# A change to a kernel

A Trainium2 kernel in Tile for eight cores. Each change is traced through the code before it is run; then its result is given, and at the end why.

## The inputs

From the reference program:

~~~python
kernel_name = 'mk_seq_preln_d1_jaxref_r4_0dbe1c'
_drawn_inputs = setup_float32
def setup_float32(seed: int=0):
    np.random.seed(seed)
    _w = jnp.asarray
    def _L0_attn_setup():
        import jax, jax.numpy as jnp
        import numpy as np
        import math
        D_MODEL = 256
        NUM_HEADS = 16
        HEAD = D_MODEL // NUM_HEADS
        EPS = 1e-05
        def _layernorm(x, w, b):
            mean = jnp.mean(x, axis=-1, keepdims=True)
            var = jnp.var(x, axis=-1, keepdims=True)
            return (x - mean) * w / jnp.sqrt(var + EPS) + b
        key = jax.random.key(0)
        ks = jax.random.split(key, 5)
        x = jax.random.normal(ks[0], (2, 512, D_MODEL), dtype=jnp.float32)
        wq = jax.random.uniform(ks[1], (NUM_HEADS, D_MODEL, HEAD), dtype=jnp.float32) * 0.02
        wk = jax.random.uniform(ks[2], (NUM_HEADS, D_MODEL, HEAD), dtype=jnp.float32) * 0.02
        wv = jax.random.uniform(ks[3], (NUM_HEADS, D_MODEL, HEAD), dtype=jnp.float32) * 0.02
        wo = jax.random.uniform(ks[4], (D_MODEL, D_MODEL), dtype=jnp.float32) * 0.02
        ln_w = jnp.ones((D_MODEL,), dtype=jnp.float32)
        ln_b = jnp.zeros((D_MODEL,), dtype=jnp.float32)
        return {'x': x, 'ln_w': ln_w, 'ln_b': ln_b, 'wq': wq, 'wk': wk, 'wv': wv, 'wo': wo}
    _L0_attn_in = _L0_attn_setup()
    def _L0_ffn_setup():
        import jax, jax.numpy as jnp
        import numpy as np
        B, T, E, C, H, G = (2, 512, 8, 256, 512, 16)
        key = jax.random.key(0)
        ks = jax.random.split(key, 7)
        return {'hidden_states': jax.random.normal(ks[0], (B, T, C), jnp.float32), 'w_red': jax.random.normal(ks[1], (C, G), jnp.float32) * 0.02, 'wg': jax.random.normal(ks[2], (E, G), jnp.float32), 'W1': jax.random.normal(ks[3], (E, C, H), jnp.float32) * 0.02, 'b1': jax.random.normal(ks[4], (E, H), jnp.float32) * 0.02, 'W2': jax.random.normal(ks[5], (E, H, C), jnp.float32) * 0.02, 'b2': jax.random.normal(ks[6], (E, C), jnp.float32) * 0.02}
    _L0_ffn_in = _L0_ffn_setup()
    _d = {'L0_attn_x': _L0_attn_in['x'], 'L0_attn_ln_w': _L0_attn_in['ln_w'], 'L0_attn_ln_b': _L0_attn_in['ln_b'], 'L0_attn_wq': _L0_attn_in['wq'], 'L0_attn_wk': _L0_attn_in['wk'], 'L0_attn_wv': _L0_attn_in['wv'], 'L0_attn_wo': _L0_attn_in['wo'], 'L0_ffn_w_red': _L0_ffn_in['w_red'], 'L0_ffn_wg': _L0_ffn_in['wg'], 'L0_ffn_W1': _L0_ffn_in['W1'], 'L0_ffn_b1': _L0_ffn_in['b1'], 'L0_ffn_W2': _L0_ffn_in['W2'], 'L0_ffn_b2': _L0_ffn_in['b2']}
    _x0 = _d['L0_attn_x']
    _d['L0_attn_x'] = jax.random.normal(jax.random.fold_in(jax.random.key(0), 1), (8, 1024, 256), dtype=_x0.dtype)
    del _x0
    return _d
def setup_float32(seed=0):
    import zlib
    import numpy as np
    out = dict(_drawn_inputs(seed))
    spreads = {'L0_attn_ln_w': (1.0, 0.6), 'L0_attn_ln_b': (0.0, 0.404)}
    factors = {'L0_attn_wq': 8.0,
     'L0_attn_wk': 8.0,
     'L0_attn_wv': 8.0,
     'L0_attn_wo': 8.0,
     'L0_ffn_w_red': 7.83,
     'L0_ffn_wg': 7.818,
     'L0_ffn_W1': 7.767,
     'L0_ffn_b1': 64.0,
     'L0_ffn_W2': 7.547,
     'L0_ffn_b2': 200.0}
    for name, (base, spread) in spreads.items():
        noise = np.random.default_rng([zlib.crc32(name.encode()), seed]).standard_normal(out[name].shape)
        drawn = base * np.exp(spread * noise) if base else spread * noise
        out[name] = jnp.asarray(drawn.astype(out[name].dtype))
    for name, factor in factors.items():
        out[name] = (out[name] * factor).astype(out[name].dtype)
    return out
def setup_inputs():
    return {k: jnp.asarray(v).astype(jnp.bfloat16) for k, v in setup_float32(0).items()}
~~~

## The kernel

This version passes the check below.

~~~python
import ml_dtypes
import numpy as np
from concourse import mybir
from concourse.replica_groups import PhysicalAddress, get_dma_mask_from_physical, logical_to_physical_core_id
F32 = mybir.dt.float32
BF = mybir.dt.bfloat16
U32 = mybir.dt.uint32
I32 = mybir.dt.int32
U16 = mybir.dt.uint16
ACT = mybir.ActivationFunctionType
ALU = mybir.AluOpType
AX = mybir.AxisListType
ENG = mybir.EngineType
NT = 8
SHIFT = 55.0
PAHEAD = 3.5
EARLY = [0, 1, 2, 3]
RL_MIN, RL_MAX = 1e-35, 1e30
SENDS = [[0, 1], [2, 3], [4, 5], [6], [7]]
def input_shard_spec():
    return {"L0_attn_x": (("core_a", "core_b", "hbm"), None, None)}
def _consts():
    c = np.zeros((128, 418), np.float32)
    c[:, 0:128] = np.eye(128)
    c[:, 160:192] = 8.0
    c[:, 224:256] = 8.0
    for t in range(128):
        c[t, 256 + (127 - t) // 4] = 16.0 ** ((127 - t) % 4)
    c[0, 288:416] = 1.0
    for p in range(128):
        c[p, 416 + (p // 16) % 2] = 0.25
    return c.astype(ml_dtypes.bfloat16)
def kernel(tc, ins, outs):
    nc = tc.nc
    x = ins["L0_attn_x"]
    out = outs[0]
    ctab = nc.inline_tensor(_consts(), name="ctab")
    with (
        tc.sbuf_pool(name="const", bufs=1) as cp,
        tc.sbuf_pool(name="work", bufs=5) as wp,
        tc.sbuf_pool(name="prob", bufs=16) as pp,
        tc.psum_pool(name="ps_s", bufs=3) as pss,
        tc.psum_pool(name="ps_x", bufs=2) as psx,
    ):
        fixed = tc.manual_schedule(engines={ENG.PE, ENG.Activation, ENG.SP, ENG.DVE, ENG.Pool})
        fixed.__enter__()
        nc.scalar.preload_act_table_set("natural_log_exp_and_others")
        x_sb = cp.tile([128, NT, 256], BF, name="x_sb")
        xr = x[0].rearrange("(i p) c -> p i c", p=128)
        ct = cp.tile([128, 418], BF, name="ct")
        lnw = cp.tile([128, 2], BF, name="lnw")
        lnb = cp.tile([128, 2], BF, name="lnb")
        wq = cp.tile([128, 2, 16, 16], BF, name="wq")
        wk = cp.tile([128, 2, 16, 16], BF, name="wk")
        wv = cp.tile([128, 2, 16, 16], BF, name="wv")
        wo = cp.tile([128, 2, 256], BF, name="wo")
        wred = cp.tile([128, 2, 16], BF, name="wred")
        wg = cp.tile([8, 16], BF, name="wg")
        w1s = cp.tile([128, 4, 4, 512], BF, name="w1s")
        w2s = cp.tile([128, 8, 4, 256], BF, name="w2s")
        b1s = cp.tile([128, 4, 512], BF, name="b1s")
        b2s = cp.tile([128, 4, 256], BF, name="b2s")
        ident, base8, cst, e1 = ct[:, 0:128], ct[:, 128:256], ct[:, 256:288], ct[:, 288:416]
        def load_heads(dst, src, kc):
            nc.sync.dma_start(out=dst[:, kc], in_=src[:, kc * 128:kc * 128 + 128, :].rearrange("h c e -> c h e"))
        nc.sync.dma_start(out=x_sb[:, 0:4, :], in_=xr[:, 0:4, :])
        nc.sync.dma_start(out=ct[:], in_=ctab[:, :])
        load_heads(wk, ins["L0_attn_wk"], 0)
        load_heads(wk, ins["L0_attn_wk"], 1)
        nc.sync.dma_start(out=lnw[:], in_=ins["L0_attn_ln_w"].rearrange("(k c) -> c k", c=128))
        nc.sync.dma_start(out=lnb[:], in_=ins["L0_attn_ln_b"].rearrange("(k c) -> c k", c=128))
        load_heads(wq, ins["L0_attn_wq"], 0)
        load_heads(wq, ins["L0_attn_wq"], 1)
        load_heads(wv, ins["L0_attn_wv"], 0)
        load_heads(wv, ins["L0_attn_wv"], 1)
        nc.sync.dma_start(out=x_sb[:, 4:8, :], in_=xr[:, 4:8, :])
        nc.sync.dma_start(out=wred[:], in_=ins["L0_ffn_w_red"].rearrange("(k c) g -> c k g", c=128))
        nc.sync.dma_start(out=wg[:], in_=ins["L0_ffn_wg"][:, :])
        nc.sync.dma_start(out=wo[:], in_=ins["L0_attn_wo"].rearrange("(k c) d -> c k d", c=128))
        nc.gpsimd.memset(b1s[:], 0.0)
        for g in range(2):
            nc.sync.dma_start(out=b1s[32 * g:32 * g + 1], in_=ins["L0_ffn_b1"][4 * g:4 * g + 4, :].unsqueeze(0))
        for g in range(4):
            ps = slice(32 * g, 32 * g + 32)
            e0, kk = 4 * (g % 2), g // 2
            for s in range(4):
                r0 = 64 * s + 32 * kk
                nc.sync.dma_start(out=w1s[ps, s], in_=ins["L0_ffn_W1"][e0:e0 + 4, r0:r0 + 32, :].rearrange("e q n -> q e n"))
        nc.gpsimd.memset(b2s[:], 0.0)
        for g in range(2):
            nc.sync.dma_start(out=b2s[32 * g:32 * g + 1], in_=ins["L0_ffn_b2"][4 * g:4 * g + 4, :].unsqueeze(0))
        for g in range(4):
            ps = slice(32 * g, 32 * g + 32)
            e0, kk = 4 * (g % 2), g // 2
            for s in range(8):
                r0 = 64 * s + 32 * kk
                nc.sync.dma_start(out=w2s[ps, s], in_=ins["L0_ffn_W2"][e0:e0 + 4, r0:r0 + 32, :].rearrange("e q n -> q e n"))
        mhalf = cp.tile([128, 2], F32, name="mhalf")
        nc.gpsimd.memset(mhalf[:], -0.5)
        rls = cp.tile([128, NT, 16], F32, name="rls")
        okay = cp.tile([128, NT * 16], F32, name="okay")
        bad = cp.tile([128, 2], BF, name="bad")
        ones = cp.tile([128, 16], BF, name="ones")
        nc.gpsimd.memset(ones[:], 1.0)
        flag = cp.tile([16, 4], F32, name="flag")
        flags = cp.tile([16, 8, 4], F32, name="flags")
        fsum = cp.tile([1, 1], F32, name="fsum")
        fint = cp.tile([1, 1], I32, name="fint")
        zeros = cp.tile([128, 272], BF, name="zeros")
        nc.vector.memset(zeros[:], 0.0)
        va = cp.tile([128, NT, 16, 17], BF, name="va")
        nc.gpsimd.memset(va[:, :, :, 16:17], 1.0)
        zT = [[cp.tile([128, 2, 128], BF, name=f"zT{a}{b}") for b in range(2)] for a in range(2)]
        gT = [[cp.tile([128, 4, 128], BF, name=f"gT{a}{b}") for b in range(2)] for a in range(2)]
        for a in range(2):
            for b in range(2):
                o = slice(64 - 64 * b, 128 - 64 * b)
                nc.gpsimd.memset(zT[a][b][o], 0.0)
                nc.gpsimd.memset(gT[a][b][o], 0.0)
        st = cp.tile([128, NT, 6], F32, name="st")
        mv = cp.tile([128, NT, 2], F32, name="mv")
        ab = cp.tile([128, 2, NT], F32, name="ab")
        rr = cp.tile([128, 2, NT], F32, name="rr")
        r1p = cp.tile([128, NT], F32, name="r1p")
        m1 = cp.tile([128, NT], F32, name="m1")
        xn = cp.tile([128, NT, 256], BF, name="xn")
        yT = cp.tile([128, 2, NT * 128], BF, name="yT")
        qT = cp.tile([128, 4, NT * 128], BF, name="qT")
        kT = cp.tile([128, 2, NT * 128], BF, name="kT")
        lnwf = cp.tile([128, 2], F32, name="lnwf")
        lnbf = cp.tile([128, 2], F32, name="lnbf")
        msk = cp.tile([128, 2], F32, name="msk")
        ghl = cp.tile([128, 2, 16], BF, name="ghl")
        tags = cp.tile([128, NT, 32], U16, name="tags")
        l8 = cp.tile([128, NT, 8], F32, name="l8")
        score = cp.tile([128, NT], F32, name="score")
        x1 = cp.tile([128, NT, 256], F32, name="x1")
        at = cp.tile([128, NT, 256], BF, name="at")
        hs = cp.tile([128, NT, 512], F32, name="hs")
        gs = cp.tile([128, NT, 512], BF, name="gs")
        res = cp.tile([128, NT, 256], BF, name="res")
        every = [cp.tile([128, 8, len(g), 256], BF, name=f"every{a}") for a, g in enumerate(SENDS)]
        def stats(t0, n):
            for i in range(t0, t0 + n):
                nc.vector.bn_stats(st[:, i, :], x_sb[:, i, :])
            for i in range(t0, t0 + n):
                nc.vector.bn_aggr(mv[:, i, :], st[:, i, :])
        def stats_end(t0, n):
            ts = slice(t0, t0 + n)
            nc.vector.tensor_scalar_add(ab[:, 0, ts], mv[:, ts, 1], 1e-5)
            nc.vector.tensor_scalar(ab[:, 1, ts], mv[:, ts, 1], 1.0 + 1e-5, 1e-10, ALU.mult, ALU.add)
        def xnorm(i):
            nc.vector.tensor_scalar(xn[:, i, :], x_sb[:, i, :], mv[:, i, 0:1], rr[:, 1, i:i + 1], ALU.subtract, ALU.mult)
        def base(t0, n):
            ts = slice(t0, t0 + n)
            nc.gpsimd.tensor_scalar_add(r1p[:, ts], rr[:, 0, ts], 1.0)
            nc.gpsimd.tensor_mul(m1[:, ts], mv[:, ts, 0], rr[:, 0, ts])
            for i in range(t0, t0 + n):
                nc.gpsimd.tensor_scalar(x1[:, i, :], x_sb[:, i, :], r1p[:, i:i + 1], m1[:, i:i + 1], ALU.mult, ALU.subtract)
        use_s = [False]
        def ptile(shape, dt, name):
            if use_s[0]:
                return pss.tile(shape, dt, name=name, tag="s")
            return psx.tile(shape, dt, name=name, tag="x")
        def seg(pe, first=True, evac=None, busy=0.0, lat=0.0, cond=None, total=None, act=None, late=None, pool=None):
            return dict(pe=pe, first=first, evac=evac, busy=busy, lat=lat, cond=cond, act=act, late=late, pool=pool, total=pe if total is None else total)
        def copy(dst, src, late):
            if late and tail[0]:
                nc.scalar.copy(dst, src)
            else:
                nc.vector.tensor_copy(dst, src)
        tail = [False]
        def proj(i):
            cs = slice(i * 128, i * 128 + 128)
            if i > 3:
                yield seg(0, evac=0.26, cond=lambda: i in lndone)
                xnorm(i)
            yield seg(0.14, evac=0.51)
            tp = ptile([128, 2, 128], BF, "tp")
            for kc in range(2):
                nc.tensor.transpose(tp[:, kc, :], xn[:, i, kc * 128:(kc + 1) * 128], ident)
            for kc in range(2):
                nc.vector.tensor_scalar(yT[:, kc, cs], tp[:, kc, :], lnwf[:, kc:kc + 1], lnbf[:, kc:kc + 1], ALU.mult, ALU.add)
            for w, kind in ((wk, 0), (wq, 1)):
                yield seg(0.28, evac=0.33 if kind == 0 else 0.6)
                p = ptile([128, 2, 128], F32, "pj")
                for c in range(2):
                    for kc in range(2):
                        nc.tensor.matmul(p[:, c, :], w[:, kc, 8 * c:8 * c + 8, :].rearrange("p a b -> p (a b)"), yT[:, kc, cs], start=kc == 0, stop=kc == 1)
                if kind == 0:
                    nc.vector.tensor_copy(kT[:, :, cs], p[:])
                else:
                    nc.vector.tensor_mul(
                        qT[:, :, cs].rearrange("p (c a) t -> p c a t", a=2),
                        p[:].unsqueeze(2).to_broadcast([128, 2, 2, 128]),
                        msk[:].unsqueeze(1).unsqueeze(3).to_broadcast([128, 2, 2, 128]))
            qready[i] = True
            yield seg(0.28, evac=0.33)
            p = ptile([128, 256], F32, "pv")
            for kc in range(2):
                nc.tensor.matmul(p[:], yT[:, kc, cs], wv[:, kc].rearrange("p a b -> p (a b)"), start=kc == 0, stop=kc == 1)
            nc.vector.tensor_copy(va[:, i, :, 0:16], p[:].rearrange("p (h e) -> p h e", h=16))
        def gate_weights():
            identf = cp.tile([128, 128], F32, name="identf")
            nc.gpsimd.tensor_copy(identf[:], ident)
            wgf = cp.tile([8, 16], F32, name="wgf")
            wgsq = cp.tile([8, 16], F32, name="wgsq")
            ss = cp.tile([8, 2], F32, name="ss")
            rn = cp.tile([8, 1], F32, name="rn")
            wgn = cp.tile([8, 16], F32, name="wgn")
            wredf = cp.tile([128, 2, 16], F32, name="wredf")
            yield seg(0, evac=0.8)
            nc.vector.tensor_copy(wgf[:], wg[:])
            nc.vector.tensor_mul(wgsq[:], wgf[:], wgf[:])
            nc.vector.reduce_sum(ss[:, 0:1], wgsq[:], axis=AX.X)
            nc.vector.tensor_scalar_max(ss[:, 1:2], ss[:, 0:1], 1e-8)
            nc.vector.tensor_copy(wredf[:], wred[:])
            yield seg(0, pool=0.55)
            nc.gpsimd.tensor_tensor(rn[:], ss[:, 1:2], mhalf[0:8, 0:1], ALU.pow)
            yield seg(0, evac=0.15)
            nc.vector.tensor_scalar_mul(wgn[:], wgf[:], rn[:])
            yield seg(0.6, evac=0.45)
            gps = ptile([16, 512], F32, "gps")
            for kc in range(2):
                nc.tensor.transpose(gps[:, kc * 128:128 + kc * 128], wredf[:, kc, :], identf[:])
            nc.tensor.transpose(gps[:, 256:264], wgn[:], identf[0:8, 0:8])
            wT = cp.tile([16, 264], F32, name="wT")
            nc.vector.tensor_copy(wT[:], gps[:, 0:264])
            yield seg(0.3, evac=0.2)
            gp2 = ptile([128, 2, 8], F32, "gp2")
            for kc in range(2):
                nc.tensor.matmul(gp2[:, kc, :], wT[:, kc * 128:128 + kc * 128], wT[:, 256:264], start=True, stop=True)
            nc.vector.tensor_copy(ghl[:, :, 0:8], gp2[:])
            nc.vector.tensor_sub(ghl[:, :, 8:16], gp2[:], ghl[:, :, 0:8])
            gdone.append(1)
        gdone = []
        qready = {}
        diag_done = [False]
        lndone = set()
        def divide(i, acc):
            av = acc[:].rearrange("p (h e) -> p h e", e=17)
            rl = rls[:, i]
            nc.vector.reciprocal(rl, av[:, :, 16])
            nc.vector.tensor_mul(at[:, i, :].rearrange("p (h e) -> p h e", h=16), av[:, :, 0:16], rl.unsqueeze(2).to_broadcast([128, 16, 16]))
        hdone = set()
        odone = set()
        sent = set()
        def post(i):
            last = i == NT - 1
            yield seg(0.14, evac=0.2, late=(0, 0.27))
            tp = ptile([128, 2, 128], BF, "tpa")
            for kc in range(2):
                nc.tensor.transpose(tp[:, kc, :], at[:, i, kc * 128:(kc + 1) * 128], ident)
            aT = wp.tile([128, 2, 128], BF, name="aT")
            copy(aT[:], tp[:], True)
            yield seg(0.28, evac=0.34, busy=0.87)
            ow = ptile([128, 256], F32, "ow")
            for kc in range(2):
                nc.tensor.matmul(ow[:], aT[:, kc, :], wo[:, kc, :], start=kc == 0, stop=kc == 1)
            nc.vector.tensor_add(x1[:, i, :], ow[:], x1[:, i, :])
            st2 = wp.tile([128, 6], F32, name="st2")
            mv2 = wp.tile([128, 2], F32, name="mv2")
            nc.vector.bn_stats(st2[:], x1[:, i, :])
            nc.vector.bn_aggr(mv2[:], st2[:])
            rs = wp.tile([128, 4], F32, name="rs")
            nc.vector.tensor_scalar_add(rs[:, 0:1], mv2[:, 1:2], 1e-5)
            yield seg(0, pool=0.55)
            nc.gpsimd.tensor_tensor(rs[:, 1:2], rs[:, 0:1], mhalf[:, 0:1], ALU.pow)
            if last:
                lndone.add("last")
            yield seg(0, evac=0.33)
            z = wp.tile([128, 256], BF, name="z")
            nc.vector.tensor_scalar(z[:], x1[:, i, :], mv2[:, 0:1], rs[:, 1:2], ALU.subtract, ALU.mult)
            yield seg(0.14, evac=0.4, late=(0.2, 0.27), cond=lambda: i < 2 or i - 2 in hdone)
            ze, zo = zT[i % 2]
            tp2 = ptile([128, 2, 128], BF, "tpz")
            for kc in range(2):
                nc.tensor.transpose(tp2[:, kc, :], z[:, kc * 128:(kc + 1) * 128], ident)
            nc.vector.tensor_copy(ze[0:64], tp2[0:64])
            copy(zo[64:128], tp2[64:128], True)
            yield seg(0.15, evac=0.65, busy=0.2, cond=lambda: len(gdone) > 0)
            lg = ptile([128, 8], F32, "lg")
            for n in range(8):
                kc, b, p = n // 4, n // 2 % 2, n % 2
                nc.tensor.matmul(lg[:], (ze, zo)[b][:, kc, :], ghl[:, kc, 8 * p:8 * p + 8], start=n == 0, stop=n == 7)
            mx = wp.tile([128, 8], F32, name="mx")
            ix = wp.tile([128, 8], U32, name="ix")
            nc.vector.max_with_indices(mx[:], ix[:], lg[:])
            tb = wp.tile([128, 128], BF, name="tb")
            nc.vector.tensor_scalar(l8[:, i], lg[:], mx[:, 0:1], None, ALU.subtract)
            nc.vector.tensor_tensor(tb[:], base8, ix[:, 0:1].to_broadcast([128, 128]), ALU.add)
            yield seg(0.03, evac=0.1)
            tg = ptile([128, 32], F32, "tg")
            nc.tensor.matmul(tg[:], tb[:], cst, start=True, stop=True)
            nc.vector.tensor_copy(tags[:, i, :], tg[:])
            yield seg(0.55, total=1.4)
            h = ptile([128, 512], F32, "h")
            nc.tensor.matmul_sparse(h[:], e1, tags[:, i, :], b1s[:], start=True, stop=False)
            nc.tensor.matmul_sparse(h[:], ze[:, 0, :], tags[:, i, :], w1s[:, 0], start=False, stop=False)
            yield seg(0.55, first=False)
            nc.tensor.matmul_sparse(h[:], zo[:, 0, :], tags[:, i, :], w1s[:, 1], start=False, stop=False)
            nc.tensor.matmul_sparse(h[:], ze[:, 1, :], tags[:, i, :], w1s[:, 2], start=False, stop=False)
            yield seg(0.28, first=False, evac=0.6, late=(0, 0.52))
            nc.tensor.matmul_sparse(h[:], zo[:, 1, :], tags[:, i, :], w1s[:, 3], start=False, stop=True)
            if tail[0]:
                nc.scalar.activation(gs[:, i, :], h[:], ACT.Gelu)
                push(second(i), T["act"] + 0.2, i + 0.6 if i < NT - 1 else -5)
            else:
                nc.vector.tensor_copy(hs[:, i, :], h[:])
                waiting.append(i)
            hdone.add(i)
            if tail[0]:
                yield seg(0, act=0.11)
                e8 = wp.tile([128, 8], F32, name="e8")
                se = wp.tile([128, 1], F32, name="se")
                nc.scalar.activation(e8[:], l8[:, i], ACT.Tanh, scale=0.5)
                yield seg(0, evac=0.95)
                nc.vector.tensor_scalar(e8[:], e8[:], -1.0, 1.0, ALU.mult, ALU.add)
                nc.vector.reciprocal(e8[:], e8[:])
                nc.vector.reduce_sum(se[:], e8[:], axis=AX.X)
                nc.vector.tensor_scalar(se[:], se[:], 2.0, -8.0, ALU.mult, ALU.add)
                nc.vector.reciprocal(score[:, i:i + 1], se[:])
                scored.add(i)
        def scores(grp):
            t0, n = grp[0], len(grp)
            assert list(grp) == list(range(t0, t0 + n))
            ts = slice(t0, t0 + n)
            e = wp.tile([128, n, 8], F32, name=f"e{n}")
            se = wp.tile([128, n], F32, name=f"se{n}")
            nc.scalar.activation(e[:], l8[:, ts], ACT.Exp)
            T["act"] += 0.12
            yield seg(0, evac=0.35)
            nc.vector.reduce_sum(se[:], e[:], axis=AX.X)
            nc.vector.reciprocal(score[:, ts], se[:])
            scored.update(grp)
        scored = set()
        waiting = []
        def gelus():
            if waiting:
                push(scores(sorted(waiting)), T["act"] + 0.2, 3)
            nc.scalar.preload_act_table_set("gelu_and_others")
            T["act"] = max(T["act"], T["pe"] - 0.3 if tail[0] else T["pe"]) + 1.3
            for i in waiting:
                nc.scalar.activation(gs[:, i, :], hs[:, i, :], ACT.Gelu)
                T["act"] += 0.52
                push(second(i), T["act"] + 0.2, i + 0.6)
            waiting.clear()
            if not tail[0]:
                nc.scalar.preload_act_table_set("natural_log_exp_and_others")
                T["act"] += 1.3
        def second(i):
            yield seg(0.28, evac=0.67, late=(0.33, 0.52), cond=lambda: i < 2 or i - 2 in odone)
            ge, go = gT[i % 2]
            tp = ptile([128, 4, 128], BF, "tpg")
            for s in range(4):
                nc.tensor.transpose(tp[:, s, :], gs[:, i, s * 128:(s + 1) * 128], ident)
            nc.vector.tensor_copy(ge[0:64], tp[0:64])
            copy(go[64:128], tp[64:128], True)
            yield seg(0.42, total=1.3)
            o = ptile([128, 256], F32, "o")
            nc.tensor.matmul_sparse(o[:], e1, tags[:, i, :], b2s[:], start=True, stop=False)
            for s in range(8):
                nc.tensor.matmul_sparse(o[:], gT[i % 2][s % 2][:, s // 2, :], tags[:, i, :], w2s[:, s], start=False, stop=s == 7)
                if s == 1 or s == 4:
                    yield seg(0.42, first=False, evac=None if s == 1 else 0.4, cond=lambda: i in scored)
            nc.vector.scalar_tensor_tensor(res[:, i, :], o[:], score[:, i:i + 1], x1[:, i, :], ALU.mult, ALU.add)
            odone.add(i)
            if not {"last", "guard"} <= lndone:
                yield seg(0, evac=0.0, cond=lambda: {"last", "guard"} <= lndone)
            for gi, grp in enumerate(SENDS):
                if gi not in sent and set(grp) <= odone:
                    sent.add(gi)
                    send(gi)
        link = []
        def guard():
            yield seg(0, evac=0.75)
            rv = rls[:].rearrange("p i h -> p (i h)")
            nc.vector.tensor_scalar(okay[:], rv, RL_MIN, None, ALU.is_ge)
            nc.vector.scalar_tensor_tensor(okay[:], rv, RL_MAX, okay[:], ALU.is_le, ALU.mult)
            nc.vector.tensor_reduce(bad[:, 0:1], okay[:], op=ALU.min, axis=AX.X)
            nc.vector.tensor_scalar(bad[:, 1:2], bad[:, 0:1], -1.0, 1.0, ALU.mult, ALU.add)
            yield seg(0.05, evac=0.1)
            fp = ptile([16, 4], F32, "fp")
            nc.tensor.matmul(fp[:], ones[:], bad[:, 1:2].to_broadcast([128, 4]), start=True, stop=True)
            nc.vector.tensor_copy(flag[:], fp[:])
            lndone.add("guard")
        def peer(arm, r):
            chip = arm.logical - arm.logical % 8
            return PhysicalAddress.from_phys(logical_to_physical_core_id(chip + r, arm.node_id_4), node_id=arm.node_id_4)
        def send(gi):
            grp = SENDS[gi]
            t0, n = grp[0], len(grp)
            if not link:
                cm = tc.collective(replica_groups=[list(range(8))], shared_outs=[ev[:] for ev in every] + [flags[:]], sems=len(SENDS) + 1)
                link.extend([cm, cm.__enter__()])
                inc = link[1].remote_dma_broadcast_einops(flags[:], flag[:], remote_sem=link[1].sems[len(SENDS)], repeat="R p f -> S p R f")
                link[1].wait_inc(link[1].sems[len(SENDS)], inc, acquire=[flags[:]])
            cc = link[1]
            ev = every[gi]
            for arm in tc.SwitchCoreId([ENG.Pool, ENG.SP], n=512):
                me, root = arm.logical % 8, peer(arm, 0)
                if me != 0:
                    cc.remote_dma(
                        ev[:, me].rearrange("p a c -> p (a c)"), res[:, t0:t0 + n].rearrange("p a c -> p (a c)"), remote_sem=cc.sems[gi],
                        pid=root.pnc, routing_id=root.rid, dma_engine_mask=get_dma_mask_from_physical(arm.pa.phys, root.phys))
                else:
                    total = sum(bin(get_dma_mask_from_physical(peer(arm, r).phys, root.phys)).count("1") for r in range(1, 8))
                    cc.wait_inc(cc.sems[gi], total, acquire=[ev[:]])
                    nc.sync.dma_start(out=out[0, t0 * 128:(t0 + n) * 128, :].rearrange("(a p) c -> p a c", p=128), in_=res[:, t0:t0 + n])
                    for a in range(n):
                        ts = slice((t0 + a) * 128, (t0 + a + 1) * 128)
                        nc.sync.dma_start(out=out[1:8, ts, :].rearrange("r p c -> p r c"), in_=ev[:, 1:8, a])
            if len(sent) == len(SENDS):
                link[0].__exit__(None, None, None)
                nc.vector.reduce_sum(fsum[:], flags[0:1].rearrange("p r f -> p (r f)"), axis=AX.X)
                nc.vector.tensor_copy(fint[:], fsum[:])
        T = dict(pe=0.0, act=0.0, dve=0.0, pool=0.0)
        x_free = [0.0, 0.0]
        s_free = [0.0, 0.0, 0.0]
        queue = []
        SEM = 0.2
        class Item:
            pass
        def advance(e):
            try:
                e.desc = next(e.gen)
            except StopIteration:
                if e in queue:
                    queue.remove(e)
                e.desc = None
        def push(gen, ready, prio):
            e = Item()
            e.gen, e.ready, e.bank, e.prio, e.desc = gen, ready, None, prio, None
            queue.append(e)
            queue.sort(key=lambda a: a.prio)
            advance(e)
            return e
        def options(e, allow_s):
            d = e.desc
            if d["cond"] is not None and not d["cond"]():
                return None
            if d["pe"] == 0:
                return max(e.ready - 0.2, 0.0), None
            if not d["first"]:
                return e.ready, e.bank
            m = 0 if x_free[0] <= x_free[1] else 1
            k = min(range(3), key=lambda a: s_free[a])
            if not allow_s or x_free[m] <= max(T["pe"], e.ready) or x_free[m] <= s_free[k]:
                return max(e.ready, x_free[m]), ("x", m)
            return max(e.ready, s_free[k]), ("s", k)
        def set_free(bank, t):
            (x_free if bank[0] == "x" else s_free)[bank[1]] = t
        def emit(e, start, bank):
            d = e.desc
            if d["pool"] is not None:
                T["pool"] = max(T["pool"], e.ready) + d["pool"]
                e.ready = T["pool"] + SEM
                advance(e)
                return
            if d["act"] is not None:
                T["act"] = max(T["act"], e.ready) + d["act"]
                e.ready = T["act"] + SEM
                advance(e)
                return
            if d["pe"] > 0:
                e.bank = bank
                use_s[0] = bank[0] == "s"
                T["pe"] = max(T["pe"], start) + d["pe"]
                done = T["pe"]
            else:
                done = max(start, 0.0)
            if d["late"] is not None and tail[0]:
                td, ta = d["late"]
                end = 0.0
                if td > 0:
                    T["dve"] = max(T["dve"], done + SEM) + td
                    end = T["dve"]
                if ta > 0:
                    T["act"] = max(T["act"], done + SEM) + ta
                    end = max(end, T["act"])
                set_free(bank, end + SEM)
                e.ready = end + SEM
            elif d["evac"] is not None:
                s0 = max(T["dve"], done + (SEM if d["pe"] > 0 else 0.0))
                T["dve"] = s0 + d["evac"] + d["busy"]
                if d["pe"] > 0:
                    set_free(bank, s0 + d["evac"] + SEM)
                e.ready = s0 + d["evac"] + d["busy"] + d["lat"] + SEM
            else:
                e.ready = done
                set_free(bank, 1e9)
            advance(e)
        def finish(e):
            while e.desc is not None:
                o = options(e, True)
                if o is None:
                    for f in list(queue):
                        if f.desc["pe"] == 0 and options(f, True) is not None:
                            emit(f, *options(f, True))
                    o = options(e, True)
                emit(e, *o)
            return e.ready
        def fill_once(limit, allow_s):
            best = None
            for e in list(queue):
                o = options(e, allow_s)
                if o is None:
                    continue
                start, bank = o
                d = e.desc
                if d["pool"] is not None:
                    if e.ready <= T["pe"] + 0.25:
                        emit(e, start, None)
                        return True
                    continue
                if d["act"] is not None:
                    if e.ready <= T["act"] + 0.05:
                        emit(e, start, None)
                        return True
                    continue
                if d["pe"] == 0:
                    if start <= T["dve"] + 0.1 and start <= T["pe"] + 0.5:
                        emit(e, start, None)
                        return True
                    continue
                end = max(T["pe"], start) + d["pe"]
                if end > limit:
                    continue
                if bank[0] == "s" and d["first"]:
                    if d["evac"] is None or max(T["dve"], end + SEM) + d["evac"] + SEM > limit:
                        continue
                if start <= T["pe"] + 0.02:
                    emit(e, start, bank)
                    return True
                if best is None or start < best[1]:
                    best = (e, start, bank)
            if best is not None:
                return best
            return False
        warm = pss.tile([128, 512], F32, name="warm", tag="s")
        for _ in range(14):
            nc.tensor.matmul(warm[:, 0:272], zeros[:, 0:128], zeros[:], start=True, stop=True)
        stats(0, 4)
        stats_end(0, 4)
        nc.scalar.activation(rr[:, :, 0:4], ab[:, :, 0:4], ACT.Ln)
        nc.scalar.activation(rr[:, :, 0:4], rr[:, :, 0:4], ACT.Exp, scale=-0.5)
        for i in range(4):
            xnorm(i)
        nc.vector.tensor_copy(lnwf[:], lnw[:])
        nc.vector.tensor_copy(lnbf[:], lnb[:])
        nc.vector.tensor_copy(msk[:], ct[:, 416:418])
        lndone.update(range(4))
        use_s[0] = True
        p0 = proj(0)
        next(p0)
        next(p0)
        use_s[0] = False
        p1 = proj(1)
        next(p1)
        next(p1)
        use_s[0] = True
        next(p0)
        d0 = next(p0)
        use_s[0] = False
        def mark(t0, n):
            for i in range(t0, t0 + n):
                yield seg(0, evac=0.54)
                stats(i, 1)
            yield seg(0, evac=0.15)
            stats_end(t0, n)
            yield seg(0, act=0.35)
            nc.scalar.activation(rr[:, :, t0:t0 + n], ab[:, :, t0:t0 + n], ACT.Ln)
            nc.scalar.activation(rr[:, :, t0:t0 + n], rr[:, :, t0:t0 + n], ACT.Exp, scale=-0.5)
            lndone.update(range(t0, t0 + n))
        T["pe"] = T["dve"] = 0.0
        projs = {}
        for k, (g, d) in enumerate(((p0, d0), (p1, seg(0.28, evac=0.33)))):
            e = Item()
            e.gen, e.ready, e.bank, e.desc, e.prio = g, 0.0, None, d, -8 - k
            queue.append(e)
            projs[k] = e
        for i in range(2, NT):
            projs[i] = push(proj(i), 0.0, i - PAHEAD)
        push(mark(4, 4), 3.5, 0.2)
        push(gate_weights(), 9.0, 0.8)
        units = []
        for i in range(NT):
            order = [i] + list(range(i))
            for n, tb in enumerate(order):
                units.append((i, tb, n == 0, n == len(order) - 1))
        accs = {}
        pend = []
        def qk(u):
            i, tb, first, last = units[u]
            reserve()
            sps = ahead[0]
            ahead.clear()
            for j in range(4):
                for g in range(4):
                    gr = slice(32 * g, 32 * g + 32)
                    nc.tensor.matmul(sps[g // 2][:, g % 2, j, :], kT[gr, j // 2, tb * 128:(tb + 1) * 128], qT[gr, j, i * 128:(i + 1) * 128], start=True, stop=True)
            return sps
        burst = [None]
        def pv_wanted():
            if not pend:
                return False
            i = pend[0][0]
            if burst[0] is not None or len(pend) >= 6:
                return True
            mine = [a for a in pend if a[0] == i]
            return any(a[3] for a in mine) or (i == NT - 1 and len(mine) >= 4)
        def pv_start():
            e = projs[pend[0][0]]
            r = max(pend[0][4], e.ready)
            if burst[0] is None:
                return max(r, min(x_free))
            return r
        def pv():
            i, tb, Ps, last, ready = pend.pop(0)
            T["pe"] = max(T["pe"], ready, finish(projs[i]))
            if i not in accs:
                acc = psx.tile([128, 272], F32, name="acc", tag="x")
                nc.tensor.matmul(acc[:], zeros[:, 0:128], zeros[:], start=True, stop=False, skip_group_check=True)
                accs[i] = acc
                m = 0 if x_free[0] <= x_free[1] else 1
                T["pe"] = max(T["pe"], x_free[m]) + 0.15
                x_free[m] = 1e9
                burst[0] = m
            acc = accs[i]
            for pr in range(2):
                for gi in range(2):
                    for j in range(4):
                        hh = 8 * (j // 2) + 2 * (2 * pr + gi) + j % 2
                        nc.tensor.matmul(acc[:, hh * 17:hh * 17 + 17], Ps[pr][:, gi, j, :], va[:, tb, hh, :], start=False, stop=last, skip_group_check=True)
            T["pe"] += 0.44
            if last:
                divide(i, acc)
                T["dve"] = max(T["dve"], T["pe"] + SEM) + 0.63
                x_free[burst[0]] = T["dve"] + SEM
                burst[0] = None
                push(post(i), T["dve"] + SEM, -9 if i == NT - 1 else i)
                if i == NT - 1:
                    push(guard(), T["dve"] + SEM, -4)
        ahead = []
        def reserve():
            if not ahead:
                ahead.append([pss.tile([128, 2, 4, 128], F32, name=f"sp{pr}", tag="s") for pr in range(2)])
                k = min(range(3), key=lambda a: s_free[a])
                ahead.append((k, s_free[k]))
                s_free[k] = 1e9
        def keep_warm(idle):
            if not ahead and min(s_free) > T["pe"]:
                return
            reserve()
            n = int(max(64, min(256, idle * 1000)))
            nc.tensor.matmul(ahead[0][0][:, 0, :, :].rearrange("p a b -> p (a b)")[:, 0:n], zeros[:, 0:128], zeros[:, 0:n], start=True, stop=True)
        def until(t_qk, slack, allow_s, stop=None):
            while True:
                if pv_wanted() and pv_start() <= T["pe"] + 0.05 and T["pe"] + 0.45 <= t_qk + slack:
                    pv()
                    continue
                r = fill_once(t_qk + slack, allow_s)
                if r is True:
                    if stop is not None:
                        return True
                    continue
                if stop is not None and t_qk > 1e7:
                    return False
                nxt = t_qk
                if pv_wanted():
                    nxt = min(nxt, pv_start())
                if r is not False:
                    nxt = min(nxt, r[1])
                if T["pe"] >= t_qk:
                    break
                idle = min(nxt, t_qk) - T["pe"]
                if idle > 0.12:
                    keep_warm(idle)
                if nxt >= t_qk:
                    break
                T["pe"] = max(T["pe"] + 0.01, nxt)
        nxt = qk(0)
        T["pe"] = 0.5
        order3 = [0, 1, 2]
        early = [False]
        for u, (i, tb, first, last) in enumerate(units):
            sps = nxt
            if EARLY and not early[0] and set(EARLY) <= hdone and T["dve"] <= T["act"] + 0.5:
                gelus()
                early[0] = True
            Ps = []
            T["act"] = max(T["act"], T["pe"] + SEM)
            ready = 0.0
            slots = order3[:2]
            for pr in range(2):
                P = pp.tile([128, 2, 4, 128], BF, name="P")
                nc.scalar.activation(P[:], sps[pr][:], ACT.Exp, bias=-SHIFT)
                T["act"] += 0.905
                ready = T["act"] + SEM
                s_free[slots[pr]] = T["act"] + SEM
                if tb == i:
                    Pf = P[:].rearrange("p a b c -> p (a b c)")
                    nc.gpsimd.affine_select(Pf, Pf, pattern=[[0, 8], [1, 128]], compare_op=ALU.is_ge, fill=0.0, base=0, channel_multiplier=-1)
                    T["pool"] = max(T["pool"], T["act"] + SEM) + 1.04
                    ready = T["pool"] + SEM
                Ps.append(P)
            if first:
                base(i, 1)
                diag_done[0] = i == NT - 1
            pend.append((i, tb, Ps, last, ready))
            pend.sort(key=lambda a: (a[0], a[3], a[4]))
            if u + 1 < len(units):
                while len(pend) > 6:
                    pv()
                t_q = 0.0
                if last:
                    e = projs[i + 1]
                    while i + 1 not in qready:
                        o = options(e, True)
                        if o is not None and o[0] <= T["pe"] + 0.1:
                            emit(e, *o)
                            continue
                        lim = 1e8 if o is None else o[0]
                        if not until(lim, 0.1, True, e):
                            T["pe"] = max(T["pe"], lim if lim < 1e7 else T["pe"] + 0.1)
                    t_q = e.ready
                t_qk = max(t_q, sorted(s_free)[1])
                until(t_qk, 0.3, True)
                reserve()
                k0, t0 = ahead[1]
                k1 = min(range(3), key=lambda a: s_free[a])
                T["pe"] = max(T["pe"], t0, s_free[k1])
                order3 = sf = [k0, k1]
                nxt = qk(u + 1)
                for a in sf[:2]:
                    s_free[a] = 1e9
                T["pe"] += 0.5
        tail[0] = True
        gelus()
        idle_ps = [None]
        def dummy(idle):
            if idle_ps[0] is None:
                idle_ps[0] = pss.tile([128, 512], F32, name="idle", tag="s")
                k = min(range(3), key=lambda a: s_free[a])
                s_free[k] = 1e9
            n = int(max(64, min(256, idle * 1000)))
            nc.tensor.matmul(idle_ps[0][:, 0:n], zeros[:, 0:128], zeros[:, 0:n], start=True, stop=True)
        while queue or pend:
            if pend and pv_start() <= T["pe"] + 0.05:
                pv()
                continue
            lim = pv_start() + 0.3 if pend else 1e8
            r = fill_once(lim, True)
            if r is True:
                continue
            nxt = T["pe"] + 0.1 if r is False else r[1]
            if pend:
                nxt = min(nxt, pv_start())
            if nxt - T["pe"] > 0.12 and min(s_free) <= T["pe"]:
                dummy(nxt - T["pe"])
            T["pe"] = max(T["pe"] + 0.01, nxt)
            T["dve"] = max(T["dve"], T["pe"] - 0.2)
            T["act"] = max(T["act"], T["pe"] - 0.2)
        fixed.__exit__(None, None, None)
        redo = nc.values_load(fint[0:1, 0:1], min_val=0, max_val=1 << 20)
        with tc.If(redo > 0):
            tail[0] = False
            use_s[0] = False
            waiting.clear()
            nc.scalar.preload_act_table_set("natural_log_exp_and_others")
            base(0, NT)
            for i in range(NT):
                n = (i + 1) * 128
                acc = psx.tile([128, 272], F32, name="acc", tag="x")
                nc.tensor.matmul(acc[:], zeros[:, 0:128], zeros[:], start=True, stop=False, skip_group_check=True)
                for j in range(4):
                    for g in range(4):
                        hh = 8 * (j // 2) + 2 * g + j % 2
                        gr = slice(32 * g, 32 * g + 32)
                        sp = pss.tile([128, 2, 4, 128], F32, name="sp0", tag="s")[:].rearrange("p a b c -> p (a b c)")
                        for c0 in range(0, n, 512):
                            c1 = min(c0 + 512, n)
                            nc.tensor.matmul(sp[:, c0:c1], qT[gr, j, i * 128:(i + 1) * 128], kT[gr, j // 2, c0:c1], start=True, stop=True)
                        sv = hs[:, 2 * (g % 2):2 * (g % 2) + 2].rearrange("p a b -> p (a b)")
                        nc.vector.tensor_copy(sv[:, 0:n], sp[:, 0:n])
                        nc.gpsimd.affine_select(sv[:, n - 128:n], sv[:, n - 128:n], pattern=[[-1, 128]], compare_op=ALU.is_ge, fill=-3e38, base=0, channel_multiplier=1)
                        m = wp.tile([128, 2], F32, name="m")
                        nc.vector.reduce_max(m[:, 0:1], sv[:, 0:n], axis=AX.X)
                        nc.vector.tensor_scalar(sv[:, 0:n], sv[:, 0:n], m[:, 0:1], None, ALU.subtract)
                        P = pp.tile([128, 2, 4, 128], BF, name="P")
                        nc.scalar.activation(P[:].rearrange("p a b c -> p (a b c)")[:, 0:n], sv[:, 0:n], ACT.Exp)
                        PT = pp.tile([128, 2, 4, 128], BF, name="P")
                        for a in range((i + 4) // 4):
                            w = min(4, i + 1 - 4 * a)
                            tp = psx.tile([128, 4, 128], BF, name="tp", tag="x")
                            for b in range(w):
                                nc.tensor.transpose(tp[:, b, :], P[:, a, b, :], ident)
                            nc.vector.tensor_copy(PT[:, a, 0:w], tp[:, 0:w])
                        for tb in range(i + 1):
                            nc.tensor.matmul(acc[:, hh * 17:hh * 17 + 17], PT[:, tb // 4, tb % 4, :], va[:, tb, hh, :], start=False, stop=tb == i, skip_group_check=True)
                divide(i, acc)
            for i in range(NT):
                for _ in post(i):
                    pass
            for _ in scores(range(NT)):
                pass
            nc.scalar.preload_act_table_set("gelu_and_others")
            for i in range(NT):
                nc.scalar.activation(gs[:, i, :], hs[:, i, :], ACT.Gelu)
                for _ in second(i):
                    pass
            for gi, grp in enumerate(SENDS):
                t0, n = grp[0], len(grp)
                ev = every[gi]
                with tc.collective(replica_groups=[list(range(8))], shared_outs=[ev[:]], sems=1) as cc:
                    inc = cc.remote_dma_broadcast_einops(
                        ev[:].rearrange("p r a c -> p r (a c)"), res[:, t0:t0 + n].rearrange("p a c -> p (a c)"), remote_sem=cc.sems[0], repeat="R p f -> S p R f")
                    cc.wait_inc(cc.sems[0], inc, acquire=[ev[:]])
                for r in range(8):
                    nc.sync.dma_start(out=out[r, t0 * 128:(t0 + n) * 128, :].rearrange("(a p) c -> p a c", p=128), in_=ev[:, r])
~~~

## The check

Each version is built for the chip and then run in the instruction-level simulator with its race detector on. The run must end, and the outputs must be finite and agree with the reference within bounds. A version can fail by a data race, a semaphore race, a deadlock, NaN or inf, wrong values, a read of memory that it has not written, or a refusal by the build. The simulator fills memory that was never written with NaN and refuses most reads of bytes that still belong to an earlier tile. Tile gives a tile its slot at its first write; tiles of one tag take their slots in the order in which the code first writes them, while other ready work may be reordered; a deadlock over slots is found when the kernel is built.

## Change 1, to the kernel above

~~~diff
--- before.py
+++ after.py
@@ -50,9 +50,9 @@
         ct = cp.tile([128, 418], BF, name="ct")
         lnw = cp.tile([128, 2], BF, name="lnw")
         lnb = cp.tile([128, 2], BF, name="lnb")
-        wq = cp.tile([128, 2, 16, 16], BF, name="wq")
-        wk = cp.tile([128, 2, 16, 16], BF, name="wk")
-        wv = cp.tile([128, 2, 16, 16], BF, name="wv")
+        wq = cp.tile([128, 16, 2, 16], BF, name="wq")
+        wk = cp.tile([128, 16, 2, 16], BF, name="wk")
+        wv = cp.tile([128, 16, 2, 16], BF, name="wv")
         wo = cp.tile([128, 2, 256], BF, name="wo")
         wred = cp.tile([128, 2, 16], BF, name="wred")
         wg = cp.tile([8, 16], BF, name="wg")
@@ -61,18 +61,17 @@
         b1s = cp.tile([128, 4, 512], BF, name="b1s")
         b2s = cp.tile([128, 4, 256], BF, name="b2s")
         ident, base8, cst, e1 = ct[:, 0:128], ct[:, 128:256], ct[:, 256:288], ct[:, 288:416]
-        def load_heads(dst, src, kc):
-            nc.sync.dma_start(out=dst[:, kc], in_=src[:, kc * 128:kc * 128 + 128, :].rearrange("h c e -> c h e"))
-        nc.sync.dma_start(out=x_sb[:, 0:4, :], in_=xr[:, 0:4, :])
+        def load_heads(dst, name):
+            nc.sync.dma_start(out=dst[:].rearrange("p h k e -> p h (k e)"), in_=ins[name].rearrange("h (p k) e -> p h (k e)", k=2))
+        nc.sync.dma_start(out=x_sb[:, 0, :], in_=xr[:, 0, :])
+        nc.sync.dma_start(out=lnw[:], in_=ins["L0_attn_ln_w"].rearrange("(c k) -> c k", k=2))
+        nc.sync.dma_start(out=lnb[:], in_=ins["L0_attn_ln_b"].rearrange("(c k) -> c k", k=2))
         nc.sync.dma_start(out=ct[:], in_=ctab[:, :])
-        load_heads(wk, ins["L0_attn_wk"], 0)
-        load_heads(wk, ins["L0_attn_wk"], 1)
-        nc.sync.dma_start(out=lnw[:], in_=ins["L0_attn_ln_w"].rearrange("(k c) -> c k", c=128))
-        nc.sync.dma_start(out=lnb[:], in_=ins["L0_attn_ln_b"].rearrange("(k c) -> c k", c=128))
-        load_heads(wq, ins["L0_attn_wq"], 0)
-        load_heads(wq, ins["L0_attn_wq"], 1)
-        load_heads(wv, ins["L0_attn_wv"], 0)
-        load_heads(wv, ins["L0_attn_wv"], 1)
+        load_heads(wk, "L0_attn_wk")
+        nc.sync.dma_start(out=x_sb[:, 1, :], in_=xr[:, 1, :])
+        load_heads(wq, "L0_attn_wq")
+        nc.sync.dma_start(out=x_sb[:, 2:4, :], in_=xr[:, 2:4, :])
+        load_heads(wv, "L0_attn_wv")
         nc.sync.dma_start(out=x_sb[:, 4:8, :], in_=xr[:, 4:8, :])
         nc.sync.dma_start(out=wred[:], in_=ins["L0_ffn_w_red"].rearrange("(k c) g -> c k g", c=128))
         nc.sync.dma_start(out=wg[:], in_=ins["L0_ffn_wg"][:, :])
@@ -172,13 +171,13 @@
         tail = [False]
         def proj(i):
             cs = slice(i * 128, i * 128 + 128)
-            if i > 3:
+            if i > 1:
                 yield seg(0, evac=0.26, cond=lambda: i in lndone)
                 xnorm(i)
             yield seg(0.14, evac=0.51)
             tp = ptile([128, 2, 128], BF, "tp")
             for kc in range(2):
-                nc.tensor.transpose(tp[:, kc, :], xn[:, i, kc * 128:(kc + 1) * 128], ident)
+                nc.tensor.transpose(tp[:, kc, :], xn[:, i].rearrange("p (c k) -> p k c", k=2)[:, kc], ident)
             for kc in range(2):
                 nc.vector.tensor_scalar(yT[:, kc, cs], tp[:, kc, :], lnwf[:, kc:kc + 1], lnbf[:, kc:kc + 1], ALU.mult, ALU.add)
             for w, kind in ((wk, 0), (wq, 1)):
@@ -186,7 +185,7 @@
                 p = ptile([128, 2, 128], F32, "pj")
                 for c in range(2):
                     for kc in range(2):
-                        nc.tensor.matmul(p[:, c, :], w[:, kc, 8 * c:8 * c + 8, :].rearrange("p a b -> p (a b)"), yT[:, kc, cs], start=kc == 0, stop=kc == 1)
+                        nc.tensor.matmul(p[:, c, :], w[:, 8 * c:8 * c + 8, kc, :], yT[:, kc, cs], start=kc == 0, stop=kc == 1)
                 if kind == 0:
                     nc.vector.tensor_copy(kT[:, :, cs], p[:])
                 else:
@@ -198,7 +197,7 @@
             yield seg(0.28, evac=0.33)
             p = ptile([128, 256], F32, "pv")
             for kc in range(2):
-                nc.tensor.matmul(p[:], yT[:, kc, cs], wv[:, kc].rearrange("p a b -> p (a b)"), start=kc == 0, stop=kc == 1)
+                nc.tensor.matmul(p[:], yT[:, kc, cs], wv[:, :, kc, :], start=kc == 0, stop=kc == 1)
             nc.vector.tensor_copy(va[:, i, :, 0:16], p[:].rearrange("p (h e) -> p h e", h=16))
         def gate_weights():
             identf = cp.tile([128, 128], F32, name="identf")
@@ -540,28 +539,31 @@
         warm = pss.tile([128, 512], F32, name="warm", tag="s")
         for _ in range(14):
             nc.tensor.matmul(warm[:, 0:272], zeros[:, 0:128], zeros[:], start=True, stop=True)
-        stats(0, 4)
-        stats_end(0, 4)
-        nc.scalar.activation(rr[:, :, 0:4], ab[:, :, 0:4], ACT.Ln)
-        nc.scalar.activation(rr[:, :, 0:4], rr[:, :, 0:4], ACT.Exp, scale=-0.5)
-        for i in range(4):
-            xnorm(i)
+        def rstd(t0, n):
+            nc.scalar.activation(rr[:, :, t0:t0 + n], ab[:, :, t0:t0 + n], ACT.Ln)
+            nc.scalar.activation(rr[:, :, t0:t0 + n], rr[:, :, t0:t0 + n], ACT.Exp, scale=-0.5)
+        stats(0, 1)
+        stats_end(0, 1)
+        rstd(0, 1)
         nc.vector.tensor_copy(lnwf[:], lnw[:])
         nc.vector.tensor_copy(lnbf[:], lnb[:])
         nc.vector.tensor_copy(msk[:], ct[:, 416:418])
-        lndone.update(range(4))
-        use_s[0] = True
+        xnorm(0)
+        stats(1, 1)
+        stats_end(1, 1)
+        rstd(1, 1)
+        lndone.update(range(2))
         p0 = proj(0)
         next(p0)
         next(p0)
+        next(p0)
+        xnorm(1)
+        use_s[0] = True
+        d0 = next(p0)
         use_s[0] = False
         p1 = proj(1)
         next(p1)
         next(p1)
-        use_s[0] = True
-        next(p0)
-        d0 = next(p0)
-        use_s[0] = False
         def mark(t0, n):
             for i in range(t0, t0 + n):
                 yield seg(0, evac=0.54)
@@ -569,8 +571,7 @@
             yield seg(0, evac=0.15)
             stats_end(t0, n)
             yield seg(0, act=0.35)
-            nc.scalar.activation(rr[:, :, t0:t0 + n], ab[:, :, t0:t0 + n], ACT.Ln)
-            nc.scalar.activation(rr[:, :, t0:t0 + n], rr[:, :, t0:t0 + n], ACT.Exp, scale=-0.5)
+            rstd(t0, n)
             lndone.update(range(t0, t0 + n))
         T["pe"] = T["dve"] = 0.0
         projs = {}
@@ -581,6 +582,7 @@
             projs[k] = e
         for i in range(2, NT):
             projs[i] = push(proj(i), 0.0, i - PAHEAD)
+        push(mark(2, 2), 0.0, -7)
         push(mark(4, 4), 3.5, 0.2)
         push(gate_weights(), 9.0, 0.8)
         units = []
~~~

### Trace

1. The hunks, in order.
 - Hunk 1: `wq`, `wk`, `wv` go from `[128, 2, 16, 16]` to `[128, 16, 2, 16]`, with the bytes unchanged at 1024 per partition.
 - Hunk 2: `load_heads` becomes one DMA per weight. `lnw` and `lnb` load as `(c k) -> c k`. `x_sb` blocks 0 to 3 arrive in three DMAs, and the queue order changes.
 - Hunk 3: `proj` normalises for itself when `i > 1`, and the transpose source is a step-2 view of `xn`.
 - Hunks 4 and 5: the projection matmuls take three-dim weight views.
 - Hunk 6: the prologue handles blocks 0 and 1 through `rstd`. The first three generator steps of `p0` use tag x; wq comes in the fourth, which uses tag s.
 - Hunks 7 and 8: `mark` calls `rstd`, and `push(mark(2, 2), 0.0, -7)` is added.

2. Does the DMA put the right weight in the right place? The source `[16, 256, 16]` under `"h (p k) e -> p h (k e)"` with k=2 has strides 32 for p, 4096 for h and 1 over 32 elements. Since k steps 16 and e covers 16, the merge is contiguous. The destination merges `(k e)` in a `[16, 2, 16]` row, also contiguous. Partition p, plane k therefore holds channel 2p+k. Dim 0 of the SBUF side is the partition, and later dims stay inside the row. The runs are 64 bytes, which costs speed only.

3. Does the activation side use the same channels? `xn[:, i].rearrange("p (c k) -> p k c", k=2)[:, kc]` is `[128, 128]`, start kc, step 2, so column c is channel 2c+kc. For kc=1 the last element is 255, inside the 256-wide block. After the transpose, partition c of plane kc is channel 2c+kc. `lnw` under `(c k) -> c k` puts channel 2c+k at [c, k], which is what `lnwf[:, kc:kc + 1]` expects. Weight, scale, bias and activation share one permutation, and the sum over 256 channels does not depend on order. The bf16 start at kc=1 is 2 bytes in, a multiple of the element size. Closed.

4. Are output columns still in head order? `w[:, 8 * c:8 * c + 8, kc, :]` is `[128, 8, 16]`, strides 32 and 1: 128 columns, heads 8c to 8c+7 with e innermost, as in the old flattening. `wv[:, :, kc, :]` is `[128, 16, 16]`, 256 columns in (h e) order, as the evacuation `"p (h e) -> p h e"` reads it.

5. Are these operands legal? The stationary view has one partition dim plus two free dims, and the moving view likewise. The Trainium skill states that an operand is a start address and step/count pairs up to a 4-D layout, with partitions from dim 0 alone, which fits. The moving count is 256 and the output is 1 KiB in one bank. Whether the builder compares shapes rather than counts is not printed for dense matmul. `matmul_sparse` takes 3-D `w1s[:, 0]`, but that is another instruction. This leaves a small residual risk.

6. Are prologue reads backed by writes? `stats(0, 1)` fills `st`/`mv` column 0, `stats_end(0, 1)` fills `ab[:, :, 0]`, `rstd(0, 1)` fills `rr[:, :, 0]`, and `xnorm(0)` reads `mv` 0 and `rr[:, 1, 0:1]`. The same chain for block 1 precedes `xnorm(1)`, which precedes `p1`'s transposes. `lnwf`, `lnbf` and `msk` are copied before the first `next(p0)`. `base(i, 1)` reads `rr` and `mv` of block i: `base(0, 1)` and `base(1, 1)` come after both chains. For i=2 it comes after row 2's score product, which needs `qready[2]`, hence `2 in lndone`, hence `rstd(2, 2)`. Closed.

7. Do the generators stop where the queue thinks? `p0` with i=0 skips the new branch. Step 1 yields the transpose segment, step 2 emits transposes and yields wk, step 3 emits wk and yields wq, and `d0 = next(p0)` emits wq, sets `qready[0]` and yields the pv segment. `p1` after two steps has emitted its transposes and holds the wk segment, matching `seg(0.28, evac=0.33)`. Both states equal the old ones. In the x slots, tp, pj and the second tp are each evacuated by DVE before reuse. In the s slots, warm and the wq tile come first. No tile is left open.

8. Can the builder's own loop stall on the new condition? `finish` does `emit(e, *o)` after one pass, which would break if `mark(2, 2)` still lacked several steps. `finish(projs[2])` runs only from `pv` for row 2, after `qready[2]`, when no condition is left. `mark`'s ACT segment needs `e.ready <= T["act"] + 0.05`, and `T["act"]` does not grow inside the `qready` loop, so the times need running.

9. Start pe 0.5. At u=0, act goes 0.7, 1.605, 2.51, and pend ready is 4.085. Row 1 needs `qready[1]`. `p1` wk goes at pe 0.78, dve 1.31. `p0` pv goes at pe 1.06, dve 1.64. `mark(2, 2)` first segment: start 0, emitted, dve 2.18, ready 2.38. `p1` wq goes at 1.51, pe 1.79, dve 2.78. The second `mark` segment: start 2.18 is at most 1.79 + 0.5, so emitted, dve 3.32. Then `qk(1)`, pe 2.305.

10. At u=1, act becomes 3.415, then 4.32. In `until(3.615, 0.3)`, `p1` pv starts at 2.98, pe 3.26, dve 3.79. `mark`'s statistics end has start 3.32, at most 3.76, so it is emitted: dve 3.94, ready 4.14. The ACT segment has 4.14 at most 4.37, so `rstd(2, 2)` is emitted, act is 4.67 and `lndone` gains 2 and 3. That is before the wait for `qready[2]`, so the stall does not arise. `proj(2)` and `proj(3)` then pass their condition. `mark(4, 4)` has ready 3.5 and is needed only after row 3's four units; by then every unit has pushed `T["act"]` about 1.8 further, ahead of DVE. A middle and late row have no changed rule.

11. Engine order under the manual schedule: DVE waits for DMAs issued earlier on SP, ACT takes `rstd(0, 1)` after DVE's `stats_end(0, 1)`, and no engine waits on something placed behind its own wait. DMA completion may come in any order, but each tile region has its own Tile dependency, and `x_sb` pieces are disjoint. No manual semaphore is touched. The send path, guard and `tc.If` branch read none of the relaid weights.

12. Forecast: the permutation is consistent, prologue writes precede reads, and the schedule loop progresses. The riskiest new access is the strided three-dim `w[:, 8 * c:8 * c + 8, kc, :]` as stationary operand. Its 128-column count and the 4-D operand layout close it, short of an unseen shape check. A pass is expected.

Verdict before the run: it passes the check (chance of passing: 85 in 100).

### Result

The version was refused by the build.

~~~text
AssertionError: matmul: the stationary operand (lhsT) lowers to [[512, 128], [32, 8], [1, 16]], which must be a [K, M] pattern with exactly one free dimension (got 3 dims including the partition dim); slice or rearrange lhsT so its free dims merge (the compiler back end: "RHS AP can only have one free dimension")
~~~

## Trying a fix

The message refuses the stationary operand `w[:, 8 * c:8 * c + 8, kc, :]` in `proj`. In the new `[128, 16, 2, 16]` tile a row has 512 elements; one head starts 32 after the last, but one plane gives only 16 adjacent elements. Hence `[[512, 128], [32, 8], [1, 16]]`: 32 is not 16, so the two free dims cannot merge, while `lhsT` must have exactly one. The projection line set it off, on the relaid tile. `wk` and `wq` both pass through it. A repair must supply 128 columns at one step while keeping the single load and channel order 2p+k. Copying each plane on chip does this; splitting the DMAs would undo the change. `wv` is the moving operand, outside this message, but its unmerged view beside a flat output is likewise best made contiguous.

~~~diff
--- before.py
+++ after.py
@@ -117,4 +117,10 @@
                 nc.gpsimd.memset(zT[a][b][o], 0.0)
                 nc.gpsimd.memset(gT[a][b][o], 0.0)
+        wkp = cp.tile([128, 2, 16, 16], BF, name="wkp")
+        wqp = cp.tile([128, 2, 16, 16], BF, name="wqp")
+        wvp = cp.tile([128, 2, 16, 16], BF, name="wvp")
+        for dst, src in ((wkp, wk), (wqp, wq), (wvp, wv)):
+            for kc in range(2):
+                nc.gpsimd.tensor_copy(dst[:, kc], src[:, :, kc, :])
         st = cp.tile([128, NT, 6], F32, name="st")
         mv = cp.tile([128, NT, 2], F32, name="mv")
@@ -181,10 +187,10 @@
             for kc in range(2):
                 nc.vector.tensor_scalar(yT[:, kc, cs], tp[:, kc, :], lnwf[:, kc:kc + 1], lnbf[:, kc:kc + 1], ALU.mult, ALU.add)
-            for w, kind in ((wk, 0), (wq, 1)):
+            for w, kind in ((wkp, 0), (wqp, 1)):
                 yield seg(0.28, evac=0.33 if kind == 0 else 0.6)
                 p = ptile([128, 2, 128], F32, "pj")
                 for c in range(2):
                     for kc in range(2):
-                        nc.tensor.matmul(p[:, c, :], w[:, 8 * c:8 * c + 8, kc, :], yT[:, kc, cs], start=kc == 0, stop=kc == 1)
+                        nc.tensor.matmul(p[:, c, :], w[:, kc, 8 * c:8 * c + 8, :].rearrange("p a b -> p (a b)"), yT[:, kc, cs], start=kc == 0, stop=kc == 1)
                 if kind == 0:
                     nc.vector.tensor_copy(kT[:, :, cs], p[:])
@@ -198,5 +204,5 @@
             p = ptile([128, 256], F32, "pv")
             for kc in range(2):
-                nc.tensor.matmul(p[:], yT[:, kc, cs], wv[:, :, kc, :], start=kc == 0, stop=kc == 1)
+                nc.tensor.matmul(p[:], yT[:, kc, cs], wvp[:, kc].rearrange("p a b -> p (a b)"), start=kc == 0, stop=kc == 1)
             nc.vector.tensor_copy(va[:, i, :, 0:16], p[:].rearrange("p (h e) -> p h e", h=16))
         def gate_weights():
~~~

Each plane is now 256 adjacent elements, so 8 heads merge into one dim of 128 and the operand forms equal those of the passing kernel. The copies move bf16 unchanged. Three tiles add 3072 bytes per partition to roughly 200,000 of about 208 KiB. Pool waits for weight DMAs that SP issues before any DMA needing a Pool memset, so no cycle arises. The remaining risk is a later fault hidden behind the build refusal. Chance of passing: 88 in 100.

The patched version passed the check.

The run confirms that merged weight views pass; it was not made on a chip. The patch cures the fault, but Pool's later work now waits for all three weight loads. The `wv` copy may be surplus. "splitting the DMAs would undo the change" goes too far: it would give up only the one load per weight, not the channel order or the new prologue.

## Why change 1 failed

The deciding rule comes from the build's own message: a dense matmul's stationary operand, without a DoubleRow `perf_mode`, may have one free dimension, counted after adjacent dims are merged. In the passing kernel each channel plane lay outside the heads, so eight heads formed one run of 128 elements and `.rearrange("p a b -> p (a b)")` could flatten it. That layout protected these lines before the change.

On a chip. The build refuses this version, so no program exists and nothing reaches a chip.

The trace in hindsight. Step 5 went wrong. It said of the stationary view that it has "one partition dim plus two free dims" and that the Trainium skill's 4-D operand layout "fits". That layout describes operands in general, so a general encoding was taken as permission for lhsT; step 12 repeated it ("the 4-D operand layout close it"). The print did hold a clue: the old line flattened the stationary weights with `.rearrange("p a b -> p (a b)")`, and the change dropped exactly that. The doubt raised was about comparing shapes or counts, not about how many free dims lhsT may have.

Step 4 had the strides and the 128 columns right, and needed only to ask whether they merge. Step 9's closing time is right too: `qk(1)` waits for the later of its two score banks, free at 1.805, and 0.5 more gives 2.305. Nothing there touches the verdict. The patched version kept the new load and the 2p+k channel order, and restored the flattened view on copied planes.

To carry over. When a change relays a weight tile that is a matmul's lhsT, without a DoubleRow `perf_mode`, work out the strides of the sliced stationary view and check that its free dims merge into one; meeting a general limit on operand dims does not show that the build accepts the view as lhsT.
